# A change to a kernel

A Trainium2 kernel in raw Bass. Each change is traced through the code before it is run; then its result is given, and at the end why.

## The inputs

The reference program's inputs, by name, type and shape:

~~~text
x: float32 [6250, 256]
src: int32 [100000]
dst: int32 [100000]
edge_weight: float32 [100000]
L0_gnn_W_weight: float32 [256, 256]
L0_gnn_W_bias: float32 [256]
L0_ffn_W_ih: float32 [1024, 256]
L0_ffn_W_hh: float32 [1024, 256]
L0_ffn_b_ih: float32 [1024]
L0_ffn_b_hh: float32 [1024]
L0_ffn_W_lin: float32 [2, 256]
L0_ffn_b_lin: float32 [2]
L0_ffn_fw_att: float32 [1, 256]
L0_ffn_bw_att: float32 [1, 256]
~~~

## The kernel

This version passes the check below. Parts that the changes do not touch are left out, as marked.

~~~python
from contextlib import ExitStack
import concourse.bass as bass
from concourse import mybir
# ... lines 4 to 9 stand in the diff
TILES = (E + NB * (P - 1)) // P + 1
TU = 10
TILES = -(-TILES // TU) * TU
SEGS, SEGL = 125, 50
WARM = 74
# ... lines 15 to 18 left out
XPR = WARM + N + WARM + SEGL
# ... lines 20 to 22 left out
CLOSED = -1.0e4
def build(nc, A, out, slow_sweeps=SEGS - 1, tol=TOL):
# ... lines 25 to 30 left out
    ds = bass.ds
# ... lines 32 to 36 left out
    with ExitStack() as ctx:
        def sb(name, shape, dt=f32):
            return ctx.enter_context(nc.sbuf_tensor(name, shape, dt))
        def pb(name, shape, dt=f32):
            return ctx.enter_context(nc.psum_tensor(name, shape, dt))
        def sem(name):
            return ctx.enter_context(nc.semaphore(name))
# ... lines 44 to 46 left out
        consts = sb("consts_sb", [P, 5, P])
        ident, iota, before, shift, ones = (consts[:, i, :] for i in range(5))
        w_gnn = sb("w_gnn", [P, 2, D])
# ... lines 50 to 57 stand in the diff
        recs = records[:].rearrange("p t k -> p (t k)")[0:EP, 0:EC * 3].rearrange("p (c k) -> p c k", k=3)
        rec2 = records[:]
        posf = sb("posf", [EP, EC])
# ... lines 61 to 78 left out
        xn = sb("xn", [P, 2, D])
        xt = sb("xt", [P, 2, 2, P])
        pr = sb("pr", [P, 2, G4])
        gmax = sb("gmax", [P, 1])
        gall = sb("gall", [P, 1])
        flag = sb("flag", [1, 1], i32)
        spare = {"rank": big_b[:].rearrange("p b f -> p (b f)")}
        spare["later"] = big_c[:].rearrange("p b f -> p (b f)")
        taken = {"rank": 0, "later": 0}
        def part(stage, shape, dt=f32):
            size = 1
            for n in shape[1:]:
                size *= n
            at = taken[stage]
            taken[stage] += size
            view = spare[stage][0:shape[0], at:at + size]
            if dt != f32:
                view = view.bitcast(dt)
            if len(shape) == 3:
                view = view.rearrange("p (a b) -> p a b", a=shape[1])
            return view
        src_sb = part("rank", [EP, EC], i32)
        dst_sb = part("rank", [EP, EC], i32)
        bk_i = part("rank", [EP, EC], i32)
        pos_i = part("rank", [EP, EC], i32)
        w_sb = part("rank", [EP, EC])
        bk = part("rank", [EP, EC])
        mask = part("rank", [EP, BU * EC // 4]).bitcast(u8).rearrange("p (b c) -> p b c", b=BU)
        bk_c = part("rank", [EP, CH])
        pos_c = part("rank", [EP, CH])
        mask_c = part("rank", [EP, BU * CH // 4]).bitcast(u8).rearrange("p (b c) -> p b c", b=BU)
        cum = part("rank", [EP, BU, CH])
        pos_t = part("rank", [EP, CH], i32)
        row_t = part("rank", [EP, CH], i32)
        row_f = part("rank", [EP, CH])
        tile_iota = part("rank", [NB, TILES])
        tile_ge = part("rank", [NB, TILES])
        table_f = part("rank", [1, TILES])
        b_hh = part("later", [P, G4])
        rows = part("later", [P, TU, D])
        oneh = part("later", [P, TU, P])
# ... lines 120 to 134 stand in the diff
        stats = sb("stats", [P, NB, 6])
        mean = sb("mean", [P, NB])
        bank = [pb(f"bank{i}", [P, 512]) for i in range(8)]
        load_w = sem("load_weights")
# ... lines 139 to 150 left out
        table_r = sem("tile_table_ready")
        placed = sem("edges_placed")
        staged = sem("scatter_staged")
# ... lines 154 to 159 stand in the diff
        gat = [sem(f"gathered{i}") for i in range(TU)]
        oh_r = sem("onehot_ready")
        prod = sem("tile_product_done")
# ... lines 163 to 179 left out
        x1_st = sem("x1_stored")
        x1_ld = sem("x1_by_segment_loaded")
        pad_r = sem("pad_rows_ready")
# ... lines 183 to 200 stand in the diff
        flg = sem("flag_ready")
        shs = sem("shift_copied")
        o_v = sem("output_chain")
        segt = sem("segment_totals_ready")
        segp = sem("segment_prefix_done")
# ... lines 206 to 208 left out
        STEPS = WARM + SEGL
        TSLOW = STEPS + slow_sweeps * SEGL
        @block.sync
        def _(sp):
            sp.dma_start(src_sb, A["src"].rearrange("(p c) -> p c", p=EP)).then_inc(load_e, 16)
            sp.dma_start(dst_sb, A["dst"].rearrange("(p c) -> p c", p=EP)).then_inc(load_e, 16)
            sp.dma_start(w_sb, A["edge_weight"].rearrange("(p c) -> p c", p=EP)).then_inc(load_e, 16)
            sp.dma_start(consts[:], A["consts"].rearrange("k p f -> p k f")).then_inc(load_c, 16)
            sp.dma_start(tile_iota, A["tile_iota"].partition_broadcast(NB)).then_inc(load_c, 16)
            sp.wait_ge(zeroed, 1)
            sp.dma_start(big_a[:, 0:NB - 1, :], A["x"][0:(NB - 1) * P, :].rearrange("(b p) f -> p b f", p=P)
                         ).then_inc(load_x, 16)
            sp.dma_start(big_a[0:LASTB, NB - 1, :], A["x"][(NB - 1) * P:N, :]).then_inc(load_x, 16)
            sp.wait_ge(zeroed, 2)
            sp.dma_start(rec_d.rearrange("(p t) k -> p (t k)", p=P),
                         rec2.rearrange("p t k -> p (t k)")).then_inc(rec_zero, 16)
            for k, (name, tile) in enumerate([("w_gnn", w_gnn), ("w_ih", w_ih), ("w_hh", w_hh)]):
                sp.dma_start(tile[:, :, :], A[name].rearrange("(k p) f -> p k f", p=P)).then_inc(load_w, 16)
# ... lines 227 to 235 stand in the diff
                first = sp.snap(t * P) if not isinstance(t, int) else t * P
                sp.wait_ge(pr_r, t + 1)
                sp.dma_start(sup_d[ds(first, P), :], pr[:, q, 0:D]).then_inc(st0[q], 16)
            with sp.Fori(0, NB // 2) as it:
# ... lines 240 to 246 left out
            sp.wait_ge(pad_r, 1)
            sp.dma_start(xp_d[0:WARM, :], pr[0:WARM, 0, :]).then_inc(pad_s, 16)
            sp.wait_ge(x1_r, 1)
            sp.dma_start(x1_d.rearrange("(b p) f -> p b f", p=P), big_b[:, 0:NB, :]).then_inc(x1_st, 16)
            def store_gate_input(t, q):
                first = sp.snap(t * P + WARM) if not isinstance(t, int) else t * P + WARM
                sp.wait_ge(pr_r2, t + 1)
                sp.dma_start(xp_d[ds(first, P), :], pr[:, q, :]).then_inc(st2[q], 16)
            sp.wait_ge(pad_s, 16)
            with sp.Fori(0, NB // 2) as it:
# ... lines 257 to 262 left out
            sp.dma_start(x1s, x1_d[0:N, :].rearrange("(k l) f -> k l f", l=SEGL)).then_inc(x1_ld, 16)
            def load_gate_input(u, t, q, first=False):
                row = t if isinstance(t, int) else sp.snap(t)
                if not first:
                    sp.wait_ge(inj, u - 1)
                sp.dma_start(xp[:, q, :], xp_d[ds(row, SEGS, step=SEGL), :]).then_inc(xp_l[q], 16)
# ... lines 269 to 273 left out
            sp.wait_ge(flg, 1)
            ok = sp.value_load(flag[0:1, 0:1], min_val=0, max_val=1)
            with sp.If(ok == 0):
                with sp.Fori(0, slow_sweeps) as sweep:
                    with sp.Fori(0, SEGL // 2) as it:
                        for q in range(2):
                            load_gate_input(sweep * SEGL + it * 2 + (STEPS + q), it * 2 + (WARM + q), q)
            for i in range(SEGL // OU):
                sp.wait_ge(res, i + 1)
                sp.dma_start(out.rearrange("(k l) f -> k l f", l=SEGL)[:, i * OU:(i + 1) * OU, :],
                             own[:, i * OU:(i + 1) * OU, :]).then_inc(out_s, 16)
            sp.wait_ge(out_s, 16 * (SEGL // OU))
        @block.gpsimd
        def _(pool):
# ... lines 288 to 291 left out
            with pool.Fori(0, EC // SU) as it:
                for q in range(2):
                    pool.wait_ge(staged, it * 2 + (q + 1))
                    pool.sem_inc(go, 1)
                    for j in range(HU):
                        pool.indirect_dma_start(
                            out=rec_d, out_offset=bass.IndirectOffsetOnAxis(ap=stg_i[:, q, j:j + 1], axis=0),
# ... lines 299 to 302 left out
            def gather(it):
                for q in range(2):
                    pool.wait_ge(gst, it * 2 + (q + 1))
                    pool.sem_inc(go, 1)
                    for j in range(GU):
                        s = q * GU + j
                        pool.indirect_dma_start(
                            out=rows[:, s, :], out_offset=None, in_=sup_d,
                            in_offset=bass.IndirectOffsetOnAxis(ap=stg_g[:, q, j:j + 1], axis=0)
# ... lines 312 to 319 stand in the diff
            GU = TU // 2
            def stage_scatter(it, q, first=False):
                if not first:
                    act.wait_ge(scat[q], it * (16 * HU))
                nc.scalar.copy(stg_i[:, q, :], posf[:, ds(it * SU + q * HU, HU)])
                nc.scalar.copy(stg_r[:, q, :, :], recs[:, ds(it * SU + q * HU, HU), :]).then_inc(staged, 1)
            def sqrt_var(nth):
                act.wait_ge(var_r, nth)
                nc.scalar.activation(tmp[:], var[:], ACT.Sqrt).then_inc(sq, 1)
            def copy_transposed(t, q, ready, used, out_ready, first=False):
                act.wait_ge(ready, t + 1)
                if not first:
                    act.wait_ge(used, t - 1)
                nc.scalar.copy(xt[:, q, :, :], bank[q][:, 0:2 * P].rearrange("p (k n) -> p k n", k=2)
# ... lines 334 to 338 left out
            with act.Fori(1, PER) as it:
# ... lines 340 to 342 left out
            with act.Fori(PER, 2 * PER) as it:
# ... lines 344 to 346 left out
            with act.Fori(2, NCH) as c:
                act.wait_ge(placed, c + 1)
                act.sem_inc(ago, 1)
                with act.Fori(0, PER) as i:
                    stage_scatter(c * PER + i, 0)
                    stage_scatter(c * PER + i, 1)
            def stage_gather(it, q, first=False):
                if not first:
                    act.wait_ge(prod, it * TU + (q * GU + GU - TU))
                src = rec2[:, ds(it * TU + q * GU, GU), :]
# ... lines 357 to 361 left out
            with act.Fori(1, TILES // TU) as it:
# ... lines 363 to 367 left out
            with act.Fori(1, NB // 2) as it:
                copy_transposed(it * 2, 0, xt_p2, pj2, xt_r2)
                copy_transposed(it * 2 + 1, 1, xt_p2, pj2, xt_r2)
# ... lines 371 to 385 stand in the diff
            act.wait_ge(flg, 1)
            ok = act.value_load(flag[0:1, 0:1], min_val=0, max_val=1)
            with act.If(ok == 0):
                with act.Fori(0, slow_sweeps) as sweep:
                    with act.Fori(0, SEGL // 2) as it:
                        for q in range(2):
                            step(sweep * SEGL + it * 2 + (STEPS + q), q)
        @block.vector
        def _(dve):
            count = [0]
            def link(ins):
                count[0] += 1
                ins.then_inc(v, 1)
                dve.wait_ge(v, count[0])
# ... lines 400 to 402 left out
            link(V.tensor_scalar(pos_i, src_sb, P - 1, None, ALU.bitwise_and))
# ... lines 404 to 407 left out
            link(V.tensor_copy(bk, bk_i))
            dve.wait_ge(load_c, 32)
            with dve.Fori(0, NB // BU) as g:
                n = g * 3 + count[0]
                V.tensor_scalar(num[:], iota[0:EP, ds(g * BU, BU)], 0.0, None, ALU.add).then_inc(v, 1)
                dve.wait_ge(v, n + 1)
                for b in range(BU):
                    ins = V.tensor_scalar(mask[:, b, :], bk, num[:, b:b + 1], 0.0, ALU.is_equal, ALU.add,
                                          accum_out=cnt_g[:, b:b + 1])
                ins.then_inc(v, 1)
                dve.wait_ge(v, n + 2)
                V.tensor_scalar(cnt[:, ds(g * BU, BU)], cnt_g[:], 0.0, None, ALU.add).then_inc(v, 1)
# ... lines 420 to 430 left out
            V.tensor_tensor(pos0[:], tmp[0:EP, :], bank[1][0:EP, 0:NB], ALU.add).then_inc(ends_r, 1)
# ... lines 432 to 436 left out
            def rank(first, last):
                per_g = 3 + BU
                each = (NB // BU) * per_g + 6
                with dve.Fori(first, last) as c:
                    m = (c - first) * each + count[0]
                    V.tensor_scalar(bk_c, bk[:, ds(c * CH, CH)], 0.0, None, ALU.add).then_inc(v, 1)
                    dve.wait_ge(v, m + 1)
                    dve.sem_inc(dgo, 1)
                    with dve.Fori(0, NB // BU) as g:
                        n = (c - first) * each + g * per_g + (count[0] + 1)
                        V.tensor_tensor(mask_c, wide(bk_c), deep(iota[0:EP, ds(g * BU, BU)]), ALU.is_equal
                                        ).then_inc(v, 1)
                        dve.wait_ge(v, n + 1)
                        for b in range(BU):
                            ins = V.tensor_tensor_scan(cum[:, b, :], mask_c[:, b, :], mask_c[:, b, :],
                                                       pos0[:, ds(g * BU + b, 1)], ALU.add, ALU.bypass)
                        ins.then_inc(v, 1)
                        dve.wait_ge(v, n + 2)
                        V.tensor_scalar(pos0[:, ds(g * BU, BU)], cum[:, :, CH - 1], 0.0, None, ALU.add).then_inc(v, 1)
                        for b in range(BU):
                            V.copy_predicated(pos_c, mask_c[:, b, :], cum[:, b, :]).then_inc(v, 1)
                            dve.wait_ge(v, n + (b + 4))
                            dve.sem_inc(dgo, 1)
                    n = (c - first) * each + (count[0] + each - 5)
# ... lines 461 to 467 left out
                    V.scalar_tensor_tensor(posf[:, ds(c * CH, CH)], pos_t, float(TILES), row_f, ALU.mult, ALU.add
                                           ).then_inc(placed, 1)
                    dve.wait_ge(placed, c + 1)
                    dve.sem_inc(v, 1)
                count[0] += each * (last - first)
            rank(0, 2)
            dve.wait_ge(ends_t, 1)
            link(V.tensor_copy(ends_col[:], bank[2][0:NB, 0:1]))
            V.tensor_scalar(tile_ge, tile_iota, ends_col[:, 0:1], None, ALU.is_ge).then_inc(ge_done, 1)
            dve.wait_ge(table_s, 1)
            V.tensor_scalar(table_f[0:1, 0:512], bank[3][0:1, 0:512], float(NB - 1), float(D), ALU.min, ALU.mult)
            link(V.tensor_scalar(table_f[0:1, 512:TILES], bank[4][0:1, 0:TILES - 512], float(NB - 1), float(D),
# ... lines 480 to 488 stand in the diff
                V.tensor_tensor(var[:], stats[:, :, 2], stats[:, :, 5], ALU.add)
                link(V.tensor_tensor(sums[:], even, odd, ALU.subtract))
                V.tensor_scalar(mean[:], mean[:], 0.5, None, ALU.mult)
                link(V.tensor_tensor(sums[:], sums[:], sums[:], ALU.mult))
                link(V.scalar_tensor_tensor(var[:], sums[:], D / 4.0, var[:], ALU.mult, ALU.add))
                V.tensor_scalar(var[:], var[:], 1.0 / D, EPS, ALU.mult, ALU.add).then_inc(var_r, 1)
                dve.wait_ge(sq, nth)
                link(V.reciprocal(rstd[:], tmp[:]))
                link(V.tensor_tensor(tmp[:], rstd[:], rstd[:], ALU.mult))
                link(V.tensor_tensor(tmp[:], tmp[:], var[:], ALU.mult))
                link(V.tensor_scalar(tmp[:], tmp[:], -0.5, 1.5, ALU.mult, ALU.add))
                link(V.tensor_tensor(rstd[:], rstd[:], tmp[:], ALU.mult))
            def normalise(rowsin, t, q, ready, free, first=False):
                if not first:
                    dve.wait_ge(free, t - 1)
                V.tensor_scalar(xn[:, q:q + 1, :], rowsin[:, ds(t, 1), :], mean[:, ds(t, 1)], rstd[:, ds(t, 1)],
                                ALU.subtract, ALU.mult).then_inc(ready, 1)
            def copy_transposed(t, q):
                dve.wait_ge(xt_p, t + 1)
                V.tensor_copy(xt[:, q, :, :], bank[q][:, 0:2 * P].rearrange("p (k n) -> p k n", k=2)
                              ).then_inc(xt_r, 1)
            def evacuate_support(t, q, first=False):
                dve.wait_ge(pj, t + 1)
                if not first:
                    dve.wait_ge(st0[q], t * 8 - q * 8)
                V.tensor_tensor(pr[:, q, 0:D], bank[2 + q][:, 0:D], b_gnn[:], ALU.add).then_inc(pr_r, 1)
            dve.wait_ge(load_x, 32)
            dve.wait_ge(zeroed, 1)
# ... lines 517 to 523 stand in the diff
            copy_transposed(0, 0)
            copy_transposed(1, 1)
            normalise(big_a, 2, 0, xn_r, xt_p)
# ... lines 527 to 536 left out
            with dve.Fori(1, NB // 2 - 1) as it:
# ... lines 538 to 540 left out
            copy_transposed(NB - 1, 0)
            evacuate_support(NB - 2, 1)
            evacuate_support(NB - 1, 0)
# ... lines 544 to 551 stand in the diff
            def onehots(it, q):
                dve.wait_ge(gst, it * 2 + q + 1)
                for j in range(GU):
                    s = q * GU + j
                    V.tensor_scalar(oneh[:, s, :], iota[:], stg_w[:, q, j, 1:2], stg_w[:, q, j, 0:1],
                                    ALU.is_equal, ALU.mult).then_inc(oh_r, 1)
            def add_tiles(it, q, vals):
                for j in range(GU):
                    s = q * GU + j
                    dve.wait_ge(prod, it * TU + (s + 1))
                    at = acc[:, ds(vals[s], D)]
                    V.tensor_tensor(at, at, bank[s % 2][:, 0:D], ALU.add).then_inc(added, 1)
                    dve.wait_ge(added, it * TU + (s + 1))
            onehots(0, 0)
            def blocks(it):
                dve.reg_load(regs, table[0:1, ds(it * TU, TU)])
                return [dve.snap(r, min_val=0, max_val=(NB - 1) * D) for r in regs]
            with dve.Fori(0, TILES // TU - 1) as it:
# ... lines 570 to 574 left out
            last = TILES // TU - 1
            vals = blocks(last)
            onehots(last, 1)
            add_tiles(last, 0, vals)
            add_tiles(last, 1, vals)
            dve.wait_ge(pad_s, 16)
            V.tensor_tensor(big_b[:, 0:NB, :], big_b[:, 0:NB, :], big_a[:, 0:NB, :], ALU.add).then_inc(x1_r, 1)
            dve.wait_ge(x1_r, 1)
            norm(big_b[:, 0:NB, :], 2)
            def evacuate_gates(t, q, first=False):
                dve.wait_ge(pj2, t + 1)
                if not first:
                    dve.wait_ge(st2[q], t * 8 - q * 8)
                for c in range(2):
                    last = V.tensor_tensor(pr[:, q, c * 512:c * 512 + 512], bank[2 + 2 * q + c][:],
                                           b_ih[:, c * 512:c * 512 + 512], ALU.add)
                last.then_inc(pr_r2, 1)
# ... lines 592 to 598 left out
            with dve.Fori(1, NB // 2 - 1) as it:
                for q in range(2):
                    normalise(big_b, it * 2 + (q + 2), q, xn_r2, xt_p2)
                    evacuate_gates(it * 2 + q, q)
            normalise(big_b, NB - 1, 0, xn_r2, xt_p2)
# ... lines 604 to 664 stand in the diff
                                      ALU.subtract)
            link(ins)
            V.tensor_reduce(gmax[:], gap, AX.XY, ALU.max, apply_absolute_value=True).then_inc(gapd, 1)
            dve.wait_ge(gapa, 1)
            V.tensor_scalar(flag[:], gall[0:1, :], tol, None, ALU.is_le).then_inc(flg, 1)
            dve.wait_ge(flg, 1)
            ok = dve.value_load(flag[0:1, 0:1], min_val=0, max_val=1)
# ... lines 672 to 697 stand in the diff
                V.tensor_tensor(part_o, part_o, base.rearrange("k (o f) -> k o f", o=1).broadcast_to([SEGS, OU, D]),
                                ALU.add).then_inc(res, 1)
        @block.tensor
        def _(pe):
            mm = nc.tensor.matmul
            pe.wait_ge(load_c, 32)
            pe.wait_ge(counted, 1)
            mm(bank[1][0:EP, 0:NB], before[0:EP, 0:EP], cnt[:], start=True, stop=True)
            mm(bank[0][:, 0:NB], ones[0:EP, :], cnt[:], start=True, stop=True).then_inc(prefixed, 1)
            pe.wait_ge(ends_r, 1)
            mm(bank[2][0:NB, 0:1], ends[0:1, :], ones[0:1, 0:1], start=True, stop=True).then_inc(ends_t, 1)
            pe.wait_ge(ge_done, 1)
            mm(bank[3][0:1, 0:512], ones[0:NB, 0:1], tile_ge[:, 0:512], start=True, stop=True)
            mm(bank[4][0:1, 0:TILES - 512], ones[0:NB, 0:1], tile_ge[:, 512:TILES], start=True, stop=True
               ).then_inc(table_s, 1)
            def transpose_rows(t, q, ready, copied, done, first=False):
                pe.wait_ge(ready, t + 1)
                if not first:
                    pe.wait_ge(copied, t - 1)
                for k in range(2):
                    ins = nc.tensor.transpose(bank[q][:, k * P:(k + 1) * P], xn[:, q, k * P:(k + 1) * P], ident[:])
                ins.then_inc(done, 1)
            def project_support(t, q, first=False):
                pe.wait_ge(xt_r, t + 1)
                if not first:
                    pe.wait_ge(pr_r, t - 1)
                for k in range(2):
                    ins = mm(bank[2 + q][:, 0:D], xt[:, q, k, :], w_gnn[:, k, :], start=k == 0, stop=k == 1)
                ins.then_inc(pj, 1)
            def project_gates(t, q, first=False):
                pe.wait_ge(xt_r2, t + 1)
                if not first:
                    pe.wait_ge(pr_r2, t - 1)
                for c in range(2):
                    for k in range(2):
                        ins = mm(bank[2 + 2 * q + c][:], xt[:, q, k, :], w_ih[:, k, c * 512:(c + 1) * 512],
                                 start=k == 0, stop=k == 1)
                ins.then_inc(pj2, 1)
            def all_blocks(project, ready, copied, done):
                transpose_rows(0, 0, ready, copied, done, True)
                transpose_rows(1, 1, ready, copied, done, True)
                project(0, 0, True)
                transpose_rows(2, 0, ready, copied, done)
                project(1, 1, True)
                transpose_rows(3, 1, ready, copied, done)
                with pe.Fori(1, NB // 2 - 1) as it:
                    project(it * 2, 0)
                    transpose_rows(it * 2 + 2, 0, ready, copied, done)
                    project(it * 2 + 1, 1)
                    transpose_rows(it * 2 + 3, 1, ready, copied, done)
                project(NB - 3, 0)
# ... lines 749 to 755 stand in the diff
                    pe.wait_ge(oh_r, it * TU + (s + 1))
                    pe.wait_ge(gat[s], it * 16 + 16)
                    if not (first and s < 2):
                        pe.wait_ge(added, it * TU + (s - 1))
                    mm(bank[s % 2][:, 0:D], oneh[:, s, :], rows[:, s, :], start=True, stop=True).then_inc(prod, 1)
            tile_products(0, True)
# ... lines 762 to 837 stand in the diff
    consts[1] = np.arange(P)[None, :]
    consts[2] = np.triu(np.ones((P, P)), 1)
    consts[3] = np.eye(P, k=1)
    consts[4] = 1.0
    arrays = {
        "x": a["x"], "src": a["src"], "dst": a["dst"], "edge_weight": a["edge_weight"],
# ... lines 844 to 850 stand in the diff
    arrays = {f"in_{k}": np.ascontiguousarray(val) for k, val in arrays.items()}
    nc = bacc.Bacc("TRN2", target_bir_lowering=False, num_devices=1)
    aps = {k[3:]: nc.dram_tensor(k, val.shape, mybir.dt.from_np(val.dtype), kind="ExternalInput").ap()
# ... lines 854 to 856 left out
    r = run(nc, [arrays], core_ids=[0])
    return r.results[0]["out"]
~~~

## The check

Each version is built for the chip and then run in the instruction-level simulator with its race detector on. The run must end, and the outputs must be finite and agree with the reference within bounds. A version can fail by a data race, a semaphore race, a deadlock, NaN or inf, wrong values, a read of memory that it has not written, or a refusal by the build. The simulator fills memory that was never written with NaN and refuses most reads of bytes that still belong to an earlier tile.

## Change 1, to the kernel above

~~~diff
--- before.py
+++ after.py
@@ -4,6 +4,7 @@
 N, D, E = 6250, 256, 100000
 P = 128
 G4 = 4 * D
+H = D // 2
 EP, EC = 125, 800
 NB = -(-N // P)
 LASTB = N - (NB - 1) * P
@@ -50,8 +51,8 @@
         b_gnn = sb("b_gnn", [P, D])
         w_ih = sb("w_ih", [P, 2, G4])
         b_ih = sb("b_ih_sb", [P, G4])
-        w_lin = sb("w_lin", [P, 2, D])
-        b_lin = sb("b_lin", [P, 2])
+        w_lin = sb("w_lin", [P, 2, 2])
+        b_lin = sb("b_lin", [1, 2])
         fw = sb("fw", [P, D])
         bw = sb("bw", [P, D])
         records = sb("records", [P, TILES, 3])
@@ -120,15 +121,15 @@
         w_hh = part("later", [P, 2, G4])
         xp = part("later", [SEGS, 2, G4])
         h_s = part("later", [SEGS, 2, D])
-        c_s = part("later", [SEGS, 2, D])
+        gc = part("later", [SEGS, 2 * 2 * 2 * H]).rearrange("p (x q s f) -> p x q s f", x=2, q=2, s=2)
         start = part("later", [SEGS, 2, D])
-        gap = part("later", [P, 2, D])
         h_t = part("later", [P, 2, SEGS])
-        act_g, act_i, act_f, act_o, act_c = (part("later", [SEGS, D]) for _ in range(5))
+        act_if, prod2 = (part("later", [SEGS, 2, 2 * H]) for _ in range(2))
+        gap = xn[:]
+        act_o = xt[0:SEGS, 0]
+        act_c = xt[0:SEGS, 1]
         late = records[:].rearrange("p t k -> p (t k)")
-        run, diff, base, ig, fc, t_h, t_w, t_s = (late[0:SEGS, i * D:(i + 1) * D] for i in range(8))
-        dots = sb("dots", [SEGS, 2])
-        dot0 = sb("dot0", [SEGS, 1])
+        run, diff, base, t_h, t_s, t_m, t_w = (late[0:SEGS, i * D:(i + 1) * D] for i in range(7))
         gate = sb("gate", [SEGS, 1])
         own = big_a[0:SEGS, 0:SEGL, :]
         x1s = big_b[0:SEGS, 0:SEGL, :]
@@ -154,6 +155,7 @@
         scat = [sem(f"scattered{i}") for i in range(2)]
         go = sem("gpsimd_may_issue")
         dgo = sem("vector_may_loop")
+        pgo = sem("tensor_may_loop")
         ago = sem("scalar_may_loop")
         rec_l = sem("records_loaded")
         gst = sem("gather_staged")
@@ -183,18 +185,20 @@
         pad_s = sem("pad_rows_stored")
         xp_l = [sem(f"gate_input_loaded{i}") for i in range(2)]
         inj = sem("gate_input_in_psum")
-        gi_r = sem("gates_gi_ready")
-        f_r = sem("gate_f_ready")
-        o_r = sem("gate_o_ready")
-        a_gi = sem("act_gi_done")
-        a_f = sem("act_f_done")
-        a_o = sem("act_o_done")
-        a_c = sem("tanh_c_done")
-        s_m = sem("state_products_done")
-        s_c = sem("c_ready")
-        s_h = sem("h_ready")
-        t_p = sem("h_transposed_in_psum")
-        t_r = sem("h_transposed_ready")
+        g_r = [sem(f"gates_ready{x}") for x in range(2)]
+        a_if = [sem(f"act_g_i_f_done{x}") for x in range(2)]
+        a_o = [sem(f"act_o_done{x}") for x in range(2)]
+        a_c = [sem(f"tanh_c_done{x}") for x in range(2)]
+        p_r = [sem(f"state_products_ready{x}") for x in range(2)]
+        c_r = [sem(f"c_ready{x}") for x in range(2)]
+        h_r = [sem(f"h_ready{x}") for x in range(2)]
+        t_p = [sem(f"h_transposed_in_psum{x}") for x in range(2)]
+        t_r = [sem(f"h_transposed_ready{x}") for x in range(2)]
+        begun = sem("output_constants_ready")
+        began = sem("sum_begun")
+        dot_r = sem("logits_ready")
+        gate_r = sem("gate_ready")
+        h_used = sem("h_used_for_output")
         shf = sem("state_shifted")
         gapd = sem("gap_measured")
         gapa = sem("gap_over_all")
@@ -227,9 +231,8 @@
             sp.dma_start(b_gnn[:], A["b_gnn"].partition_broadcast(P)).then_inc(load_w, 16)
             sp.dma_start(b_ih[:], A["b_ih"].partition_broadcast(P)).then_inc(load_w, 16)
             sp.dma_start(b_hh, A["b_hh"].partition_broadcast(P)).then_inc(load_w, 16)
-            for l in range(2):
-                sp.dma_start(w_lin[:, l, :], A["w_lin"][l, :].partition_broadcast(P)).then_inc(load_w, 16)
-            sp.dma_start(b_lin[:], A["b_lin"].partition_broadcast(P)).then_inc(load_w, 16)
+            sp.dma_start(w_lin[:, :, :], A["w_lin"].rearrange("p (k l) -> p k l", k=2)).then_inc(load_w, 16)
+            sp.dma_start(b_lin[:], A["b_lin"].rearrange("(o l) -> o l", o=1)).then_inc(load_w, 16)
             sp.dma_start(fw[:], A["fw"].partition_broadcast(P)).then_inc(load_w, 16)
             sp.dma_start(bw[:], A["bw"].partition_broadcast(P)).then_inc(load_w, 16)
             def store_support(t, q, nth):
@@ -312,8 +315,49 @@
                         ).then_inc(gat[s], 16)
             with pool.Fori(0, TILES // TU) as it:
                 gather(it)
+            G = nc.gpsimd
+            def output(j, n, q):
+                h = h_s[:, q, :]
+                row = x1s[:, ds(j, 1), :].rearrange("k l f -> k (l f)")
+                at = own[:, ds(j, 1), :].rearrange("k l f -> k (l f)")
+                pool.wait_ge(gate_r, n + 1)
+                G.tensor_tensor(t_w, h, gate[:, 0:1].broadcast_to([SEGS, D]), ALU.mult).then_inc(o_v, 1)
+                pool.wait_ge(o_v, n * 5 + 1)
+                G.tensor_tensor(run, run, t_w, ALU.add)
+                G.tensor_tensor(t_m, t_w, fw[0:SEGS, :], ALU.mult)
+                G.tensor_tensor(t_h, h, row, ALU.add).then_inc(o_v, 1)
+                pool.wait_ge(o_v, n * 5 + 2)
+                G.tensor_tensor(t_h, t_h, h, ALU.add).then_inc(h_used, 1)
+                G.tensor_tensor(t_s, run, diff, ALU.mult).then_inc(o_v, 1)
+                pool.wait_ge(o_v, n * 5 + 3)
+                G.tensor_tensor(t_h, t_h, t_m, ALU.subtract).then_inc(o_v, 1)
+                pool.wait_ge(o_v, n * 5 + 4)
+                G.tensor_tensor(at, t_h, t_s, ALU.add).then_inc(o_v, 1)
+            pool.wait_ge(begun, 1)
+            pool.wait_ge(x1_ld, 16)
+            G.memset(run, 0.0).then_inc(began, 1)
+            pool.wait_ge(began, 1)
+            with pool.Fori(0, SEGL // 2) as it:
+                for q in range(2):
+                    output(it * 2 + q, it * 2 + q, q)
             pool.wait_ge(gapd, 1)
             nc.gpsimd.partition_all_reduce(gall[:], gmax[:], P, RMAX).then_inc(gapa, 1)
+            pool.wait_ge(flg, 1)
+            ok = pool.value_load(flag[0:1, 0:1], min_val=0, max_val=1)
+            with pool.If(ok == 0):
+                with pool.Fori(0, slow_sweeps) as sweep:
+                    pool.wait_ge(o_v, sweep * (5 * SEGL) + 5 * SEGL)
+                    pool.sem_inc(go, 1)
+                    G.memset(run, 0.0).then_inc(began, 1)
+                    pool.wait_ge(began, sweep + 2)
+                    pool.sem_inc(go, 1)
+                    with pool.Fori(0, SEGL // 2) as it:
+                        for q in range(2):
+                            output(it * 2 + q, sweep * SEGL + it * 2 + (SEGL + q), q)
+                pool.wait_ge(o_v, 5 * SEGL * (slow_sweeps + 1))
+                pool.sem_inc(go, 1)
+            pool.wait_ge(o_v, 5 * SEGL)
+            pool.sem_inc(segt, 1)
         @block.scalar
         def _(act):
             HU = SU // 2
@@ -371,15 +415,23 @@
             copy_transposed(NB - 1, 0, xt_p2, pj2, xt_r2)
             act.preload_act_table_set("sigmoid_and_others")
             def step(u, q):
-                act.wait_ge(gi_r, u + 1)
-                nc.scalar.activation(act_g, bank[3 * q][0:SEGS, 0:D], ACT.Tanh)
-                nc.scalar.activation(act_i, bank[3 * q][0:SEGS, D:2 * D], ACT.Sigmoid).then_inc(a_gi, 1)
-                act.wait_ge(f_r, u + 1)
-                nc.scalar.activation(act_f, bank[3 * q + 1][0:SEGS, 0:D], ACT.Sigmoid).then_inc(a_f, 1)
-                act.wait_ge(o_r, u + 1)
-                nc.scalar.activation(act_o, bank[3 * q + 2][0:SEGS, 0:D], ACT.Sigmoid).then_inc(a_o, 1)
-                act.wait_ge(s_c, u + 1)
-                nc.scalar.activation(act_c, c_s[:, q, :], ACT.Tanh).then_inc(a_c, 1)
+                def candidate(x):
+                    act.wait_ge(g_r[x], u + 1)
+                    nc.scalar.activation(gc[:, x, q, 0, :], bank[2 * q + x][0:SEGS, 0:H], ACT.Tanh)
+                    nc.scalar.activation(act_if[:, x, :], bank[2 * q + x][0:SEGS, H:3 * H], ACT.Sigmoid
+                                         ).then_inc(a_if[x], 1)
+                def output_gate(x):
+                    nc.scalar.activation(act_o[:, x, :], bank[2 * q + x][0:SEGS, 3 * H:4 * H], ACT.Sigmoid
+                                         ).then_inc(a_o[x], 1)
+                def tanh_c(x):
+                    act.wait_ge(c_r[x], u + 1)
+                    nc.scalar.activation(act_c[:, x, :], gc[:, x, 1 - q, 1, :], ACT.Tanh).then_inc(a_c[x], 1)
+                candidate(0)
+                output_gate(0)
+                candidate(1)
+                tanh_c(0)
+                output_gate(1)
+                tanh_c(1)
             with act.Fori(0, STEPS // 2) as it:
                 step(it * 2, 0)
                 step(it * 2 + 1, 1)
@@ -480,9 +532,10 @@
                                  ALU.min, ALU.mult))
             link(V.tensor_copy(table[:], table_f))
             def norm(rowsin, nth):
-                with dve.Fori(0, NB) as b:
-                    V.bn_stats(stats[:, ds(b, 1), :].rearrange("p o k -> p (o k)"),
-                               rowsin[:, ds(b, 1), :].rearrange("p o f -> p (o f)"))
+                with dve.Fori(0, NB // 7) as b:
+                    for i in range(7):
+                        V.bn_stats(stats[:, ds(b * 7 + i, 1), :].rearrange("p o k -> p (o k)"),
+                                   rowsin[:, ds(b * 7 + i, 1), :].rearrange("p o f -> p (o f)"))
                 link(V.memset(ends_col[:], 0.0))
                 even, odd = stats[:, :, 1], stats[:, :, 4]
                 V.tensor_tensor(mean[:], even, odd, ALU.add)
@@ -517,7 +570,7 @@
             norm(big_a[:, 0:NB, :], 1)
             rank(2, NCH)
             link(V.memset(big_b[:], 0.0))
-            dve.wait_ge(load_w, 16 * 11)
+            dve.wait_ge(load_w, 16 * 10)
             V.tensor_tensor(b_ih[:], b_ih[:], b_hh, ALU.add)
             normalise(big_a, 0, 0, xn_r, xt_p, True)
             normalise(big_a, 1, 1, xn_r, xt_p, True)
@@ -544,8 +597,10 @@
             dve.wait_ge(st0[0], 16 * (NB // 2 + 1))
             dve.wait_ge(st0[1], 16 * (NB // 2))
             link(V.memset(pr[:], 0.0))
-            V.memset(pr[0:WARM, 0, D:2 * D], CLOSED)
-            V.memset(pr[0:WARM, 0, 3 * D:4 * D], CLOSED).then_inc(pad_r, 1)
+            for x in range(2):
+                V.memset(pr[0:WARM, 0, (4 * x + 1) * H:(4 * x + 2) * H], CLOSED)
+                ins = V.memset(pr[0:WARM, 0, (4 * x + 3) * H:(4 * x + 4) * H], CLOSED)
+            ins.then_inc(pad_r, 1)
             GU = TU // 2
             regs = [dve.alloc_register(f"tile_block{s}") for s in range(TU)]
             acc = big_b[:].rearrange("p b f -> p (b f)")
@@ -604,61 +659,54 @@
             evacuate_gates(NB - 3, 0)
             evacuate_gates(NB - 2, 1)
             evacuate_gates(NB - 1, 0)
-            V.tensor_tensor(diff, fw[0:SEGS, :], bw[0:SEGS, :], ALU.subtract)
+            V.tensor_tensor(diff, fw[0:SEGS, :], bw[0:SEGS, :], ALU.subtract).then_inc(begun, 1)
             V.memset(gap, 0.0)
-            V.memset(c_s, 0.0).then_inc(s_m, 1)
-            V.memset(h_t, 0.0).then_inc(t_r, 1)
-            dve.wait_ge(s_m, 1)
-            def step(u, q, extra, j=None, done=None):
-                dve.wait_ge(a_gi, u + 1)
-                V.tensor_tensor(ig, act_g, act_i, ALU.mult).then_inc(s_m, 1)
-                dve.wait_ge(a_f, u + 1)
-                V.tensor_tensor(fc, act_f, c_s[:, 1 - q, :], ALU.mult).then_inc(s_m, 1)
-                dve.wait_ge(s_m, u * 2 + 3)
-                V.tensor_tensor(c_s[:, q, :], ig, fc, ALU.add).then_inc(s_c, 1)
-                dve.wait_ge(a_c, u + 1)
-                V.tensor_tensor(h_s[:, q, :], act_o, act_c, ALU.mult).then_inc(s_h, 1)
-                copy_h(u + extra)
-                if j is not None:
-                    outputs(j, q, done)
-            def copy_h(n):
-                dve.wait_ge(t_p, n + 1)
-                V.tensor_copy(h_t, bank[6][:, 0:2 * P].rearrange("p (k n) -> p k n", k=2)[:, :, 0:SEGS]
-                              ).then_inc(t_r, 1)
-            OPS = 8
-            def outputs(j, q, done):
-                n = done * OPS
-                h = h_s[:, q, :]
-                at = own[:, ds(j, 1), :].rearrange("k l f -> k (l f)")
-                for l in range(2):
-                    ins = V.tensor_tensor_reduce(out=t_w if l else t_s, in0=h, in1=w_lin[0:SEGS, l, :], scale=1.0,
-                                                 scalar=0.0, op0=ALU.mult, op1=ALU.add, accum_out=dots[:, l:l + 1])
-                ins.then_inc(o_v, 1)
-                V.scalar_tensor_tensor(t_h, h, 2.0, x1s[:, ds(j, 1), :].rearrange("k l f -> k (l f)"),
-                                       ALU.mult, ALU.add).then_inc(o_v, 1)
-                dve.wait_ge(o_v, n + 1)
-                V.tensor_tensor(dot0[:], dots[:, 0:1], b_lin[0:SEGS, 0:1], ALU.add).then_inc(o_v, 1)
-                dve.wait_ge(o_v, n + 3)
-                V.scalar_tensor_tensor(gate[:], dots[:, 1:2], b_lin[0:SEGS, 1:2], dot0[:], ALU.add, ALU.is_gt
-                                       ).then_inc(o_v, 1)
-                dve.wait_ge(o_v, n + 4)
-                V.scalar_tensor_tensor(run, h, gate[:, 0:1], run, ALU.mult, ALU.add).then_inc(o_v, 1)
-                V.scalar_tensor_tensor(t_w, h, gate[:, 0:1], fw[0:SEGS, :], ALU.mult, ALU.mult).then_inc(o_v, 1)
-                dve.wait_ge(o_v, n + 6)
-                V.tensor_tensor(t_s, run, diff, ALU.mult)
-                V.tensor_tensor(t_h, t_h, t_w, ALU.subtract).then_inc(o_v, 1)
-                dve.wait_ge(o_v, n + 7)
-                V.tensor_tensor(at, t_h, t_s, ALU.add).then_inc(o_v, 1)
+            V.memset(gc, 0.0)
+            V.memset(h_t, 0.0).then_inc(t_r[0], 1)
+            dve.wait_ge(t_r[0], 1)
+            dve.sem_inc(t_r[1], 1)
+            def copy_h(x, n):
+                dve.wait_ge(t_p[x], n + 1)
+                V.tensor_copy(h_t[:, x, :], bank[4 + x][:, 0:SEGS]).then_inc(t_r[x], 1)
+            def step(u, q, extra, done=None):
+                def products(x):
+                    dve.wait_ge(a_if[x], u + 1)
+                    V.tensor_tensor(prod2[:, x, :], gc[:, x, q, :, :].rearrange("p s f -> p (s f)"), act_if[:, x, :],
+                                    ALU.mult).then_inc(p_r[x], 1)
+                def new_c(x):
+                    dve.wait_ge(p_r[x], u + 1)
+                    V.tensor_tensor(gc[:, x, 1 - q, 1, :], prod2[:, x, 0:H], prod2[:, x, H:2 * H], ALU.add
+                                    ).then_inc(c_r[x], 1)
+                def new_h(x):
+                    dve.wait_ge(a_c[x], u + 1)
+                    V.tensor_tensor(h_s[:, q, x * H:(x + 1) * H], act_o[:, x, :], act_c[:, x, :], ALU.mult
+                                    ).then_inc(h_r[x], 1)
+                products(0)
+                new_c(0)
+                products(1)
+                if done is not None:
+                    dve.wait_ge(h_used, done)
+                new_h(0)
+                new_c(1)
+                if done is not None:
+                    compare(done)
+                copy_h(0, u + extra)
+                new_h(1)
+                copy_h(1, u + extra)
+            def compare(done):
+                dve.wait_ge(dot_r, done)
+                V.tensor_scalar(gate[:], bank[6][0:SEGS, 1:2], bank[6][0:SEGS, 0:1], None, ALU.is_gt).then_inc(gate_r, 1)
             with dve.Fori(0, WARM // 2) as it:
                 step(it * 2, 0, 0)
                 step(it * 2 + 1, 1, 0)
             V.tensor_copy(start[:, 0, :], h_s[:, 1, :])
-            V.tensor_copy(start[:, 1, :], c_s[:, 1, :])
-            link(V.memset(run, 0.0))
-            dve.wait_ge(x1_ld, 16)
-            with dve.Fori(0, SEGL // 2) as it:
+            V.tensor_copy(start[:, 1, :].rearrange("p (x f) -> p x f", x=2), gc[:, :, 0, 1, :])
+            step(WARM, 0, 0)
+            step(WARM + 1, 1, 0, 1)
+            with dve.Fori(1, SEGL // 2) as it:
                 for q in range(2):
-                    step(it * 2 + (WARM + q), q, 0, it * 2 + q, it * 2 + q)
+                    step(it * 2 + (WARM + q), q, 0, it * 2 + q)
+            compare(SEGL)
             dve.wait_ge(shf, 1)
             for k in range(2):
                 ins = V.tensor_tensor(gap[0:SEGS, k, :], bank[7][0:SEGS, k * D:(k + 1) * D], start[:, k, :],
@@ -672,26 +720,27 @@
             with dve.If(ok == 0):
                 with dve.Fori(0, slow_sweeps) as sweep:
                     dve.wait_ge(shf, sweep + 1)
-                    dve.wait_ge(o_v, sweep * (SEGL * OPS) + SEGL * OPS)
-                    V.memset(run, 0.0)
+                    dve.wait_ge(h_used, sweep * SEGL + SEGL)
                     V.tensor_copy(h_s[:, 1, :], bank[7][0:SEGS, 0:D])
-                    V.tensor_copy(c_s[:, 1, :], bank[7][0:SEGS, D:2 * D]).then_inc(shs, 1)
-                    dve.wait_ge(shs, sweep + 1)
-                    copy_h(sweep * (SEGL + 1) + STEPS)
+                    V.tensor_copy(gc[:, :, 0, 1, :], bank[7][0:SEGS, D:2 * D].rearrange("p (x f) -> p x f", x=2)
+                                  ).then_inc(shs, 1)
+                    for x in range(2):
+                        copy_h(x, sweep * (SEGL + 1) + STEPS)
+                    u0, n0 = sweep * SEGL + STEPS, sweep * SEGL + SEGL
+                    step(u0, 0, sweep + 1)
+                    step(u0 + 1, 1, sweep + 1, n0 + 1)
                     dve.sem_inc(dgo, 1)
-                    with dve.Fori(0, SEGL // 2) as it:
+                    with dve.Fori(1, SEGL // 2) as it:
                         for q in range(2):
-                            step(sweep * SEGL + it * 2 + (STEPS + q), q, sweep + 1,
-                                 it * 2 + q, sweep * SEGL + it * 2 + (SEGL + q))
+                            step(sweep * SEGL + it * 2 + (STEPS + q), q, sweep + 1, sweep * SEGL + it * 2 + (SEGL + q))
+                    compare(n0 + SEGL)
                 dve.wait_ge(shf, slow_sweeps + 1)
-                dve.wait_ge(t_r, STEPS + slow_sweeps * (SEGL + 1) + 1)
-                dve.wait_ge(o_v, SEGL * OPS * (slow_sweeps + 1))
+                for x in range(2):
+                    dve.wait_ge(t_r[x], STEPS + slow_sweeps * (SEGL + 1) + 1)
                 dve.sem_inc(dgo, 1)
-            dve.wait_ge(o_v, SEGL * OPS)
-            V.memset(dot0[:], 0.0).then_inc(segt, 1)
             dve.wait_ge(segp, 1)
-            V.tensor_tensor(base, bank[6][0:SEGS, D:2 * D], bw[0:SEGS, :], ALU.mult)
-            link(V.tensor_tensor(t_s, bank[6][0:SEGS, 0:D], diff, ALU.mult))
+            V.tensor_tensor(base, bank[5][0:SEGS, D:2 * D], bw[0:SEGS, :], ALU.mult)
+            link(V.tensor_tensor(t_s, bank[5][0:SEGS, 0:D], diff, ALU.mult))
             link(V.tensor_tensor(base, base, t_s, ALU.add))
             for i in range(SEGL // OU):
                 part_o = own[:, i * OU:(i + 1) * OU, :]
@@ -749,7 +798,7 @@
                 transpose_rows(NB - 1, 0, ready, copied, done)
                 project(NB - 2, 1)
                 project(NB - 1, 0)
-            pe.wait_ge(load_w, 16 * 11)
+            pe.wait_ge(load_w, 16 * 10)
             all_blocks(project_support, xn_r, xt_r, xt_p)
             def tile_products(it, first=False):
                 for s in range(TU):
@@ -762,76 +811,95 @@
             with pe.Fori(1, TILES // TU) as it:
                 tile_products(it)
             all_blocks(project_gates, xn_r2, xt_r2, xt_p2)
-            PARTS = ((0, 0, 2 * D, gi_r), (1, 2 * D, D, f_r), (2, 3 * D, D, o_r))
             def inject(u, nth, q, first=False):
                 pe.wait_ge(xp_l[q], nth * 16 + 16)
                 if not first:
-                    pe.wait_ge(a_o, u - 1)
-                for c, at, width, _ in PARTS:
-                    ins = mm(bank[3 * q + c][0:SEGS, 0:width], ident[0:SEGS, 0:SEGS], xp[:, q, at:at + width],
+                    pe.wait_ge(a_o[1], u - 1)
+                for x in range(2):
+                    ins = mm(bank[2 * q + x][0:SEGS, :], ident[0:SEGS, 0:SEGS], xp[:, q, x * 512:(x + 1) * 512],
                              start=True, stop=False)
                 ins.then_inc(inj, 1)
             def recur(u, q, extra):
-                pe.wait_ge(t_r, u + extra + 1)
-                for c, at, width, ready in PARTS:
-                    for k in range(2):
-                        ins = mm(bank[3 * q + c][0:SEGS, 0:width], h_t[:, k, :], w_hh[:, k, at:at + width],
+                for k in range(2):
+                    pe.wait_ge(t_r[k], u + extra + 1)
+                    for x in range(2):
+                        ins = mm(bank[2 * q + x][0:SEGS, :], h_t[:, k, :], w_hh[:, k, x * 512:(x + 1) * 512],
                                  start=False, stop=k == 1)
-                    ins.then_inc(ready, 1)
-            def transpose_h(q):
+                        if k == 1:
+                            ins.then_inc(g_r[x], 1)
+            def logits(n):
+                if not isinstance(n, int) or n > 0:
+                    pe.wait_ge(gate_r, n)
+                mm(bank[6][0:SEGS, 0:2], ones[0:1, 0:SEGS], b_lin[:], start=True, stop=False)
                 for k in range(2):
-                    ins = nc.tensor.transpose(bank[6][:, k * P:k * P + SEGS], h_s[:, q, k * P:(k + 1) * P],
-                                              ident[0:SEGS, 0:SEGS])
-                ins.then_inc(t_p, 1)
+                    ins = mm(bank[6][0:SEGS, 0:2], h_t[:, k, :], w_lin[:, k, :], start=False, stop=k == 1)
+                ins.then_inc(dot_r, 1)
+            def transpose_h(q, x):
+                nc.tensor.transpose(bank[4 + x][:, 0:SEGS], h_s[:, q, x * H:(x + 1) * H], ident[0:SEGS, 0:SEGS]
+                                    ).then_inc(t_p[x], 1)
             def shift_state():
-                for k, state in enumerate((h_s, c_s)):
-                    ins = mm(bank[7][0:SEGS, k * D:(k + 1) * D], shift[0:SEGS, 0:SEGS], state[:, 1, :],
-                             start=True, stop=True)
-                ins.then_inc(shf, 1)
-            def pair(u, nth, extra, last=False):
-                for q in range(2):
-                    recur(u + q, q, extra)
-                    if not (last and q):
-                        inject(u + (q + 1), nth + q, 1 - q)
-                    pe.wait_ge(s_h, u + (q + 1))
-                    transpose_h(q)
+                mm(bank[7][0:SEGS, 0:D], shift[0:SEGS, 0:SEGS], h_s[:, 1, :], start=True, stop=True)
+                mm(bank[7][0:SEGS, D:2 * D].rearrange("p (x f) -> p x f", x=2), shift[0:SEGS, 0:SEGS],
+                   gc[:, :, 0, 1, :], start=True, stop=True).then_inc(shf, 1)
+            def one(u, nth, q, extra, n=None, last=False, first=False):
+                recur(u, q, extra)
+                if n is not None:
+                    logits(n)
+                if not last:
+                    inject(u + 1, nth, 1 - q, first)
+                for x in range(2):
+                    pe.wait_ge(h_r[x], u + 1)
+                    transpose_h(q, x)
+            def after_last(n, transposed):
+                for x in range(2):
+                    pe.wait_ge(t_r[x], transposed)
+                logits(n)
+                shift_state()
             pe.wait_ge(pr_r2, NB)
             inject(0, 0, 0, True)
-            recur(0, 0, 0)
-            inject(1, 0, 1, True)
-            pe.wait_ge(s_h, 1)
-            transpose_h(0)
-            recur(1, 1, 0)
-            inject(2, 1, 0)
-            pe.wait_ge(s_h, 2)
-            transpose_h(1)
-            with pe.Fori(1, STEPS // 2 - 1) as it:
-                pair(it * 2, it, 0)
-            pair(STEPS - 2, STEPS // 2 - 1, 0, True)
-            shift_state()
+            one(0, 0, 0, 0, first=True)
+            one(1, 1, 1, 0)
+            with pe.Fori(1, WARM // 2) as it:
+                one(it * 2, it, 0, 0)
+                one(it * 2 + 1, it + 1, 1, 0)
+            one(WARM, WARM // 2, 0, 0)
+            one(WARM + 1, WARM // 2 + 1, 1, 0, 0)
+            with pe.Fori(WARM // 2 + 1, STEPS // 2 - 1) as it:
+                one(it * 2, it, 0, 0, it * 2 - (WARM + 1))
+                one(it * 2 + 1, it + 1, 1, 0, it * 2 - WARM)
+            one(STEPS - 2, STEPS // 2 - 1, 0, 0, SEGL - 3)
+            one(STEPS - 1, STEPS // 2, 1, 0, SEGL - 2, last=True)
+            after_last(SEGL - 1, STEPS + 1)
             pe.wait_ge(flg, 1)
             ok = pe.value_load(flag[0:1, 0:1], min_val=0, max_val=1)
             with pe.If(ok == 0):
                 with pe.Fori(0, slow_sweeps) as sweep:
                     pe.wait_ge(shs, sweep + 1)
-                    transpose_h(1)
-                    first = sweep * SEGL + STEPS
-                    nth = sweep * (SEGL // 2) + STEPS // 2
-                    inject(first, nth, 0)
-                    with pe.Fori(0, SEGL // 2 - 1) as it:
-                        pair(sweep * SEGL + it * 2 + STEPS, sweep * (SEGL // 2) + it + STEPS // 2, sweep + 1)
-                    pair(sweep * SEGL + (STEPS + SEGL - 2), sweep * (SEGL // 2) + (STEPS // 2 + SEGL // 2 - 1),
-                         sweep + 1, True)
-                    shift_state()
+                    for x in range(2):
+                        transpose_h(1, x)
+                    u0, n0 = sweep * SEGL + STEPS, sweep * SEGL + SEGL
+                    m0 = sweep * (SEGL // 2) + STEPS // 2
+                    inject(u0, m0, 0)
+                    one(u0, m0, 0, sweep + 1)
+                    one(u0 + 1, m0 + 1, 1, sweep + 1, n0)
+                    pe.sem_inc(pgo, 1)
+                    with pe.Fori(1, SEGL // 2 - 1) as it:
+                        u, m = sweep * SEGL + it * 2 + STEPS, sweep * (SEGL // 2) + it + STEPS // 2
+                        one(u, m, 0, sweep + 1, sweep * SEGL + it * 2 + (SEGL - 1))
+                        one(u + 1, m + 1, 1, sweep + 1, sweep * SEGL + it * 2 + SEGL)
+                    one(u0 + (SEGL - 2), m0 + (SEGL // 2 - 1), 0, sweep + 1, n0 + (SEGL - 3))
+                    one(u0 + (SEGL - 1), m0 + SEGL // 2, 1, sweep + 1, n0 + (SEGL - 2), last=True)
+                    after_last(n0 + (SEGL - 1), sweep * (SEGL + 1) + (STEPS + 1 + SEGL + 1))
             pe.wait_ge(segt, 1)
-            mm(bank[6][0:SEGS, 0:D], before[0:SEGS, 0:SEGS], run, start=True, stop=True)
-            mm(bank[6][0:SEGS, D:2 * D], ones[0:SEGS, 0:SEGS], run, start=True, stop=True).then_inc(segp, 1)
+            mm(bank[5][0:SEGS, 0:D], before[0:SEGS, 0:SEGS], run, start=True, stop=True)
+            mm(bank[5][0:SEGS, D:2 * D], ones[0:SEGS, 0:SEGS], run, start=True, stop=True).then_inc(segp, 1)
 def kernel(**inputs):
     import numpy as np
     import concourse.bacc as bacc
     from concourse.bass_utils import run_bass_kernel_spmd as run
     def gates_first(a):
-        return np.concatenate([a[2 * D:3 * D], a[0:D], a[D:2 * D], a[3 * D:4 * D]], axis=0)
+        parts = a.reshape(4, 2, H, *a.shape[1:])
+        return parts[[2, 0, 1, 3]].swapaxes(0, 1).reshape(a.shape)
     a = {k: np.asarray(val) for k, val in inputs.items()}
     consts = np.zeros((5, P, P), np.float32)
     consts[0] = np.eye(P)
@@ -844,7 +912,7 @@
         "w_gnn": a["L0_gnn_W_weight"].T, "b_gnn": a["L0_gnn_W_bias"],
         "w_ih": gates_first(a["L0_ffn_W_ih"]).T, "w_hh": gates_first(a["L0_ffn_W_hh"]).T,
         "b_ih": gates_first(a["L0_ffn_b_ih"]), "b_hh": gates_first(a["L0_ffn_b_hh"]),
-        "w_lin": a["L0_ffn_W_lin"], "b_lin": a["L0_ffn_b_lin"],
+        "w_lin": a["L0_ffn_W_lin"].reshape(2, 2, P).transpose(2, 1, 0).reshape(P, 4), "b_lin": a["L0_ffn_b_lin"],
         "fw": a["L0_ffn_fw_att"].reshape(D), "bw": a["L0_ffn_bw_att"].reshape(D),
         "consts": consts, "tile_iota": np.arange(TILES, dtype=np.float32),
     }
~~~

### Trace

1. Hunks in order.
 - Constants and tiles: `H = 128`. `w_lin` becomes [P,2,2] and `b_lin` [1,2]. `c_s` becomes half of `gc`. `act_if` and `prod2` are new. `gap` moves onto `xn`, and `act_o`/`act_c` onto `xt`. `late` is cut into 7 pieces.
 - Semaphores: per-half lists `g_r, a_if, a_o, a_c, p_r, c_r, h_r, t_p, t_r`; new `begun, began, dot_r, gate_r, h_used, pgo`.
 - Sync: 3 loads for `w_lin`/`b_lin` become 2.
 - GpSimd: new `output`, with the slow sweep and `segt`.
 - Scalar: step split by halves.
 - Vector: `norm` runs 7 by 7, `load_w` wait is 16*10, pad memsets by half, new `step`/`compare`, slow path, bank 5 for totals.
 - Tensor: `inject`, `recur` on banks 0-3, transposes to banks 4/5, `logits` to bank 6, `one`, `after_last`.
 - Host: gate order by half, `w_lin` layout.

2. Space. In "later", `c_s` (512), `gap` (512) and five 256-wide tiles (1280) leave, 2304 words. `gc` (8*128 = 1024), `act_if` and `prod2` (512 each) enter, 2048 words. The part shrinks by 256 words. `late` has TILES*3 = 830*3 = 2490 words, and 7*256 = 1792 fit. Semaphores: 12 names go, 18+6 come. The full total includes unprinted names, but 12 more is small growth.

3. Load count. One DMA fewer in `load_w`, so 11 becomes 10; both waits say `16 * 10`. Consistent.

4. `norm`: Fori(0, 7) times 7 gives rows 0..48, NB = 49. All rows of `stats` are written.

5. Do the new aliases collide with late readers? `V.memset(gap, 0.0)` writes `xn` after `evacuate_gates(NB - 1, 0)` waited on `pj2` ≥ 49, and the last transposes of `xn` precede those matmuls on the tensor queue, where MATMULs complete in order. `act_o` in `xt` is written only after `g_r[x]`, hence after `pe.wait_ge(pr_r2, NB)`. The aliases hold.

6. PSUM. Step u uses banks 2q and 2q+1; transposes use 4 and 5; logits 6; shift 7. `inject(u+1)` waits `a_o[1]` ≥ u, so the scalar engine has finished all reads of step u-1 from the same pair of banks. Each bank's injection is a full 512 columns with `start=True`, and the recurrent products accumulate. Banks 4/5 last held gates, evacuated by `pr_r2` = NB.

7. Operands. `compare` reads `bank[6]` column 1 as a tensor and column 0 as a pointer scalar; the Trainium skill's PSUM page allows one PSUM tensor input and does not count pointer scalars. The GpSimd operands in `output` are all SBUF: `h_s`, `gate`, `run`, `diff`, `fw`, `x1s`, `own` and the temporaries `t_w`, `t_m`, `t_h`, `t_s`. The logits bias matmul has K = 1 on both operands, from partition 0. No refusal is visible.

8. Warm-up, u = 0: `t_r[0]` = 1 from the memset, `t_r[1]` = 1 from `sem_inc`. Tensor: recur needs `u + 1` = 1, then `g_r` = 1. Scalar: tanh and sigmoids, `a_if[0]` = 1. Vector: products, `p_r[0]` = 1, `c_r[0]` = 1, `new_h(0)` after `a_c[0]` = 1. Scalar's order (candidate 0, output gate 0, candidate 1, tanh_c 0) needs nothing later from Vector. Transposes give `t_p[x]` = 1 and the copies `t_r[x]` = 2. Middle trip u = 40: recur waits 41, present after step 39's copies. The last warm-up step u = 73 writes `gc[:, x, 0, 1, :]`, which `start` copies from slot 0. The warm-up runs.

9. Step u = 74 is `step(WARM, 0, 0)`, `done` None, so no output wait. It produces h of output 0 in `h_s[:, 0, :]`; `t_r[x]` reaches 76. On tensor, `one(WARM, ...)` has n None, so no logits.

10. Step u = 75 is `step(WARM + 1, 1, 0, 1)`, so `done` = 1. Tensor: `one(WARM + 1, ..., 0)` runs recur at `t_r` ≥ 76, then `logits(0)`, which skips its wait and makes `dot_r` = 1, then `inject(76)`, then waits `h_r[0]` ≥ 76. Vector: `products(0)`, `new_c(0)`, `products(1)`, then `dve.wait_ge(h_used, done)`, a wait for `h_used` ≥ 1, ahead of both `new_h(0)` and `compare(done)`.

11. Who makes `h_used` = 1? The only increment is in `output`: `G.tensor_tensor(t_h, t_h, h, ALU.add).then_inc(h_used, 1)`. The first call, n = 0, opens with `pool.wait_ge(gate_r, n + 1)`, a wait for `gate_r` ≥ 1. The prelude needs `begun` = 1 (set), `x1_ld` ≥ 16 (the sync load) and `began` = 1 (own memset), and can be passed.

12. Who makes `gate_r` = 1? The only increment is in `compare`. The first call in Vector's program order is `compare(1)` inside this same step, after `new_c(1)`. Nothing before it calls `compare`: warm-up steps and `step(WARM, 0, 0)` pass no `done`. The names `gate_r` and `h_used` are new in this diff, so a line it leaves untouched cannot increment them.

13. Could the count be read one lower, so that the wait already holds? `h_used` starts at 0 and the wait compares against 1. The write being guarded is `h_s[:, 1, :]`, whose previous output reader would be output -1, so the guard demands one more output than the slot needs. At `done` = 2 the same shape appears: `h_used` ≥ 2 needs output 1, gated by `gate_r` ≥ 2 from `compare(2)` after the wait. The cycle is in every such step.

14. Cycle: Vector waits for `h_used` 1; GpSimd waits for `gate_r` 1; `gate_r` comes from Vector behind its wait. Tensor then stops at `h_r[0]` ≥ 76, scalar finishes `tanh_c(0)` and `output_gate(1)` and stops at `c_r[1]` ≥ 76, and sync stops on `inj` or `flg`.

15. Remaining places. In `output`, the five `o_v` increments match waits n*5+1..4; the next output's first wait, 5(n+1)+1, covers the write of `at` before `t_h` is reused. The reads of `t_h` and `run` follow waits on their own or later instructions of the queue, each a same-partition access, so the cross-core warning for consecutive Pool instructions does not bite. The slow path's `step(u0 + 1, 1, sweep + 1, n0 + 1)` repeats the same cycle. Host order: parts [2,0,1,3] swapped by half gives g,i,f,o per half, matching columns 0:H, H:3H, 3H:4H and the pad memsets at (4x+1)H and (4x+3)H.

16. Weighing. No earlier race or refusal showed in the printed lines. The circular wait at step 75 depends on no timing and is met on every schedule, before any output is written. The forecast is a hang.

Verdict before the run: it deadlocks (chance of passing: 3 in 100).

### Result

The version deadlocked.

~~~text
DeadlockException: Deadlock detected!
simulate(): machine quiescent with 11 timeline(s) still parked — deadlock:
  Core 0: DVE waits for PL, PL waits for DVE.
  The program has branches, so an instruction said to be still to come may never run.
  Core 0: DVE is stuck at I-2056 (EventSemaphore, just before kernel.py:682): h_used_for_output (Sem184) is 0 and must be >= 1. PL I-393 (TensorTensor, kernel.py:330) would add 1, but comes 7 instructions after I-375, where PL is stuck; 3 more instructions would add to it.
  Core 0: PL is stuck at I-375 (TensorTensor, kernel.py:324): gate_ready (Sem183) is 0 and must be >= 1. DVE I-2061 (TensorScalarPtr, kernel.py:698) would add 1, but comes 3 instructions after I-2056, where DVE is stuck; 7 more instructions would add to it.
  Core 0: PE is stuck at I-2698 (Matmult, kernel.py:838): h_ready0 (Sem174) is 75 and must be >= 76. DVE I-2057 (TensorTensor, kernel.py:682) would add 1, but comes 1 instruction after I-2056, where DVE is stuck; 6 more instructions would add to it.
  Core 0: SP is stuck at I-3078 (FusedRegOps, just before kernel.py:271): gate_input_in_psum (Sem161) is 77 and must b
~~~

## Trying a fix

Steps 10 to 14 found it: DVE parks on `h_used_for_output` 0 of 1, PL on `gate_ready` 0 of 1. Slot reuse needs output `done - 2`, hence count `done - 1`. Both closing compares lack that count before overwriting `gate`, a same-family slip.

~~~diff
--- before.py
+++ after.py
@@ -685,6 +685,6 @@
                 new_c(0)
                 products(1)
-                if done is not None:
-                    dve.wait_ge(h_used, done)
+                if done is not None and not isinstance(done, int):
+                    dve.wait_ge(h_used, done - 1)
                 new_h(0)
                 new_c(1)
@@ -707,4 +707,5 @@
                 for q in range(2):
                     step(it * 2 + (WARM + q), q, 0, it * 2 + q)
+            dve.wait_ge(h_used, SEGL - 1)
             compare(SEGL)
             dve.wait_ge(shf, 1)
@@ -734,4 +735,5 @@
                         for q in range(2):
                             step(sweep * SEGL + it * 2 + (STEPS + q), q, sweep + 1, sweep * SEGL + it * 2 + (SEGL + q))
+                    dve.wait_ge(h_used, n0 + (SEGL - 1))
                     compare(n0 + SEGL)
                 dve.wait_ge(shf, slow_sweeps + 1)
~~~

Each wait now asks for an output whose gate an earlier `compare` released, so the circle is gone. The only integer `done` is 1, whose slot holds no earlier output, so its wait drops out. The waits before the closing compares keep `gate` until output 48 of the sweep has read it. Semaphore counts of increments stay unchanged. The remaining risk is a hidden fault in the GpSimd output chain or the slow path, neither reached by the first run. Chance of passing: 83 in 100.

The patched version passed the check.

The pass confirms the off-by-one and that the lowered wait breaks the cycle; the patched version was not run on a chip. No printed message shows whether the passing run took the slow path; there the cure rests on the code. The patch cures the fault and gives up no part of the change. "Both closing compares lack that count" is false of the failing version: its in-loop wait at `done = SEGL - 1` already asked for it, as in the slow path. Lowering that wait makes both additions necessary; no run tested them alone.

## Why change 1 failed

A reused `h_s` slot needs the last output that read it: the step with `done` needs output `done - 2`, so `h_used` at `done - 1`. The rule follows from the two-slot index q. Before the change, Vector computed the outputs itself, and its own waits on `o_v` kept reads ahead of the overwrite.

A chip would hang too: the Trainium skill's page "Debugging Trainium Hangs" lists an unsatisfiable set of semaphore waits as a cause.

The trace in hindsight. The forecast was right, and by the true cause. Steps 10 to 12 decided it; step 13 found the off-by-one, which the patched version's `done - 1` bears out. The message confirms step 14's stop at `h_r[0]` and settles its "sync stops on `inj` or `flg`": sync is parked on `inj` at 77, the injections for u = 0 to 76. Step 15's repeat of the cycle in the slow path is correct by the code, but the failing run did not reach it. Step 2 left the full space total open because of unprinted lines; the message shows the program reached simulation. Step 15's view of GpSimd ordering was not reached in the failing run; the patched version's pass in the simulator settles nothing about the chip there.

To carry over. When work moves to another engine through a two-way handshake, write down for each slot-reuse wait which earlier consumer it needs, and check that this consumer's trigger does not lie behind the wait, either on the same queue or through the waits of other queues. If the threshold is then lowered, recheck every other buffer that wait ordered, including after the last trip.
